# A change to a kernel

A Trainium2 kernel in raw Bass. Each change is traced through the code before it is run; then its result is given, and at the end why.

## The inputs

The reference program's inputs, by name, type and shape:

~~~text
L0_attn_x: float32 [1, 2048, 256]
L0_attn_Wq: float32 [256, 256]
L0_attn_bq: float32 [256]
L0_attn_Wk: float32 [256, 64]
L0_attn_bk: float32 [64]
L0_attn_Wv: float32 [256, 64]
L0_attn_bv: float32 [64]
L0_attn_Wo: float32 [256, 256]
L0_attn_bo: float32 [256]
L0_attn_alpha: float32 [16]
L0_ffn_w_gate_up: float32 [2048, 256]
L0_ffn_w_proj: float32 [256, 1024]
~~~

## The kernel

This version passes the check below. Parts that the changes do not touch are left out, as marked.

~~~python
import concourse.bass as bass
from concourse import mybir
from contextlib import ExitStack
import numpy as np
T, C = 2048, 256
HEADS, GROUPS, D = 16, 4, 16
RATIO = HEADS // GROUPS
F = 4 * C
BLK = 128
NBLK = T // BLK
CH = 512
NCH = T // CH
BPC = CH // BLK
KV = GROUPS * D
QK = C + KV
QKV = C + 2 * KV
QKH = HEADS + GROUPS
PARTS = 6
SPLIT = PARTS * D
ROWS = SPLIT + 3
HSTR = 100
LAG = 2
T_LEFT = [10, 8, 6, 4, 2]
PRING = 3
GW = 64
WPIECE = 512
WCOLS = (2 * F // 128) * C + (C // 128) * F
NPIECE = WCOLS // WPIECE
GU_PIECES = (2 * F // 128) * C // WPIECE
PIECE_PASS = [(2, 0), (2, 1), (2, 2)] + [(3, 0)] * 3 + [(3, 1)] * 3 + [(3, 2)] * 3
BOUND_OK = 40.0
TURN_AHEAD = [[1], []] + [[2, 3]] + [[p + 1] for p in range(3, NBLK // 2 - 1)] + [[]]
def attention_plan():
    steps = [(c, i, sb) for c in range(NCH) for i in range(RATIO) for sb in range(BPC * (c + 1))]
    plan = [("T", 0, k) for k in range(5)] + [("R", 0)]
    first = {}
    for n, (c, i, sb) in enumerate(steps):
        first.setdefault(c, n)
    last0 = first[1] - 1
    for n, (c, i, sb) in enumerate(steps):
        if n == first[c] and c > 0:
            plan.append(("R", c))
        plan.append(("S", n))
        if n >= LAG and n - LAG != last0 and n - LAG != last0 - 1:
            plan.append(("V", n - LAG))
        if n == last0:
            plan += [("V", n - 1), ("V", n)] + [("T", 1, k) for k in range(5)]
        elif 0 < c < NCH - 1:
            left = first[c + 1] - 1 - n
            if left in T_LEFT:
                plan.append(("T", c + 1, T_LEFT.index(left)))
        if c > 0 and n == first[c] + 15:
            plan.append(("O", c - 1))
        if c == NCH - 1 and n in (first[c] + 56, first[c] + 58, first[c] + 60):
            plan.append(("W", (n - first[c] - 56) // 2))
    for n in range(len(steps) - LAG, len(steps)):
        plan.append(("V", n))
    return steps, plan
def layer_kernel(nc, x_d, wq_d, bq_d, wk_d, bk_d, wv_d, bv_d, wo_d, bo_d, alpha_d, wgu_d, wp_d,
                 cos_d, sin_d, out_d):
    f32, bf16, f16, i32 = mybir.dt.float32, mybir.dt.bfloat16, mybir.dt.float16, mybir.dt.int32
    ALU, ACT, AX = mybir.AluOpType, mybir.ActivationFunctionType, mybir.AxisListType
    steps, plan = attention_plan()
    NSTEP = len(steps)
    x_v = x_d.rearrange("a (n p) c -> p (a n) c", p=BLK)
    out_v = out_d.rearrange("a (n p) c -> p (a n) c", p=BLK)
    cos_v = cos_d.rearrange("(n p) d -> p n d", p=BLK)
    sin_v = sin_d.rearrange("(n p) d -> p n d", p=BLK)
    wgu_v = wgu_d.rearrange("(r p) c -> p r c", p=128)
    wp_v = wp_d.rearrange("(r p) c -> p r c", p=128)
    ctx = ExitStack()
    with ctx:
        def sb(name, shape, dt):
            return ctx.enter_context(nc.sbuf_tensor(name, shape, dt))
        def sem(name):
            return ctx.enter_context(nc.semaphore(name))
        x = sb("x", [128, NBLK, C], f32)
        xh = sb("xh", [128, 2, T], f16)
        xl = sb("xl", [128, 2, T], f16)
        wqkv = sb("wqkv", [128, 2, QKV], f32)
        wo = sb("wo", [128, 2, C], f32)
        bqkv = sb("bqkv", [128, QKV], f32)
        brow = sb("brow", [128, QKV], bf16)
        bsel = sb("bsel", [128, 128], bf16)
        bo = sb("bo", [128, C], f32)
        alpha = sb("alpha", [128, HEADS], f32)
        cost = sb("cost", [128, NBLK, D], f32)
        sint = sb("sint", [128, NBLK, D], f32)
        qkv = sb("qkv", [128, NBLK * QKV], f32)
        qkv_v = qkv[:, :].rearrange("p (n c) -> p n c", c=QKV)
        wT = qkv[:, :].bitcast(bf16)
        wguT = wT[:, 0:2 * 2 * F].rearrange("p (a h) -> p a h", a=2)
        wpT = wT[:, 4 * F:4 * F + (F // 128) * C].rearrange("p (h c) -> p h c", c=C)
        vst = sb("vst", [128, NBLK, GROUPS, 2 * D], f32)
        qs = sb("qs", [128, BPC, QKH, HSTR], bf16)
        stacks = sb("stacks", [128, 3 * HEADS * CH], bf16)
        qst = stacks[:, 0:2 * HEADS * CH].rearrange("p (b h t) -> p b h t", b=2, h=HEADS)
        kst = stacks[:, 2 * HEADS * CH:3 * HEADS * CH].rearrange("p (g t) -> p g t", g=GROUPS)
        xT = stacks[:, HEADS * CH:2 * HEADS * CH].bitcast(f32).rearrange("p (a t) -> p a t", a=2)
        probs = sb("probs", [128, PRING * GROUPS * CH], f32)
        probs_v = probs[:, :].rearrange("p (r g t) -> p r g t", r=PRING, g=GROUPS)
        xn = probs[:, 0:NBLK * C].rearrange("p (n c) -> p n c", c=C)
        yraw = sb("yraw", [128, 2, CH], f32)
        ynum = sb("ynum", [128, 2, CH], f32)
        yden = sb("yden", [128, 2, CH], f32)
        ra = sb("ra", [128, BPC * QK], f32)
        rb = sb("rb", [128, BPC * QK], f32)
        w32 = sb("w32", [128, WPIECE], f32)
        wb = sb("wb", [128, WPIECE], bf16)
        wpos = sb("wpos", [128, WPIECE], bf16)
        wneg = sb("wneg", [128, WPIECE], bf16)
        wq = sb("wq", [128, WCOLS], bf16)
        identf = sb("identf", [128, 128], f32)
        identb = sb("identb", [128, 128], bf16)
        upneg = sb("upneg", [128, 128], f32)
        ones = sb("ones", [128, 1], f32)
        warm = sb("warm", [128, 1], f32)
        stats = sb("stats", [128, NBLK, 6], f32)
        mv = sb("mv", [128, NBLK, 2], f32)
        nmr = sb("nmr", [128, NBLK], f32)
        n2 = sb("n2", [128, BPC * QKH], f32)
        nva = sb("nva", [128, BPC * QKH], f32)
        nvb = sb("nvb", [128, BPC * QKH], f32)
        nvy = sb("nvy", [128, BPC * QKH], f32)
        rstd = sb("rstd", [128, NBLK], f32)
        gsum = sb("gsum", [128, WPIECE // GW], f32)
        gsc = sb("gsc", [128, WPIECE // GW], bf16)
# ... lines 128 to 131 left out
        bigf = sb("bigf", [128, 1], i32)
        NHT = F // 128
        HR = 6
        SS_BANK = 1
        DLAG = 4
        hparts = stacks[:, 0:HR * 3 * CH].rearrange("p (r k t) -> p r k t", r=HR, k=3)
        fr = probs[:, :].rearrange("p (n t) -> p n t", t=CH)
        silu, hbuf, res, sq, ssum = fr[:, 0:2, :], fr[:, 2:5, :], fr[:, 5:8, :], fr[:, 8:10, :], fr[:, 10:12, :]
        pp = ctx.enter_context(nc.psum_tensor("pp", [128, 8, 512], f32))
        def pair(slot):
            return pp[:, 2 * slot:2 * slot + 2, :]
        def pair16(slot):
            return pair(slot).rearrange("p b t -> p (b t)").bitcast(bf16)
        def acc(i):
            return pp[:, 6 + i % 2, :]
        x_in = [sem(f"x_in{c}") for c in range(NCH)]
        wqkv_in, small_in, wo_in, w_in = sem("wqkv_in"), sem("small_in"), sem("wo_in"), sem("w_in")
        ones_ready, const_ready = sem("ones_ready"), sem("const_ready")
        pool_step = sem("pool_step")
        dve_step = sem("dve_step")
        rstd_ready = sem("rstd_ready")
        xn_dve, xn_ready = sem("xn_dve"), sem("xn_ready")
        xT_psum = sem("xT_psum")
        xT_ready = sem("xT_ready")
        xh_ready = sem("xh_ready")
        xl_ready = sem("xl_ready")
        qkv_psum = sem("qkv_psum")
        qkv_ready = sem("qkv_ready")
        v_ready = sem("v_ready")
        bias_in, bias_ready = sem("bias_in"), sem("bias_ready")
        stack_ready = sem("stack_ready")
        turned = sem("turned")
        turned_out = sem("turned_out")
        turned_out_act = sem("turned_out_act")
        scores_ready = sem("scores_ready")
        probs_ready = sem("probs_ready")
        masked = sem("masked")
        values_done = sem("values_done")
        acc_out = sem("acc_out")
        y_in = [sem("y_in0"), sem("y_in1")]
# ... lines 172 to 190 left out
        ring = []
        users = []
        t_no = o_no = w_no = 0
        BY_ACT = [("T", c, k) for c in (0, 1) for k in (1, 3)]
        for e in plan:
            if e[0] == "S":
                for p in range(2):
                    users.append((("S", e[1], p), (probs_ready, 2 * e[1] + p + 1)))
            elif e[0] == "T":
                if e in BY_ACT:
                    users.append((e, (turned_out_act, BY_ACT.index(e) + 1)))
                else:
                    t_no += 1
                    users.append((e, (turned_out, t_no)))
            elif e[0] == "O":
                o_no += 1
                users.append((e, (o_out, o_no)))
            elif e[0] == "W":
                w_no += 1
                users.append((e, (w_turned_out, w_no)))
        SLOT = {u: k % 3 for k, (u, _) in enumerate(users)}
        FREED = {u: (users[k - 3][1] if k >= 3 else None) for k, (u, _) in enumerate(users)}
        MASKED = {}
        for n, (c, i, s) in enumerate(steps):
            if s >= BPC * c:
                MASKED[n] = len(MASKED) * 2 + 2
        LASTV = {}
        for n, (c, i, s) in enumerate(steps):
            LASTV[(c, i)] = n
        NT = 5
        PIECES = {(c, i): [] for c in range(NCH) for i in range(RATIO)}
        for k in range(NPIECE):
            PIECES[PIECE_PASS[k]].append(k)
        def offset(n):
            c, _, s = steps[n]
            return max(0, (s - BPC * c) * BLK)
        def turn_out(copy, c, k, src):
            if k == 0:
                return copy(kst[0:ROWS, :, CH * c:CH * (c + 1)].rearrange("p g (n t) -> p n g t", n=BPC),
                            src[0:ROWS, :].rearrange("p (n g t) -> p n g t", n=BPC, g=GROUPS))
            tb = k - 1
            return copy(qst[0:ROWS, c % 2, :, BLK * tb:BLK * (tb + 1)], src[0:ROWS, :].rearrange("p (h t) -> p h t", h=HEADS))
        @block.sync
        def _(sp):
            for c in range(NCH):
                sp.dma_start(x[:, BPC * c:BPC * (c + 1), :], x_v[:, BPC * c:BPC * (c + 1), :]).then_inc(x_in[c], 16)
            for u in range(2):
                for t in range(2):
                    i = 2 * t + u
                    sp.dma_start(wo[64 * u:64 * u + 64, t, :],
                                 wo_d.rearrange("(g i d) n -> i g d n", i=RATIO, d=D)[i]).then_inc(wo_in, 16)
            def load_weights(k):
                if k < GU_PIECES:
                    src = wgu_v[:, 2 * k:2 * k + 2, :]
                    dst = w32[:, :].rearrange("p (r c) -> p r c", c=C)
                else:
                    j = k - GU_PIECES
                    src = wp_v[:, j // 2, (j % 2) * WPIECE:(j % 2 + 1) * WPIECE]
                    dst = w32[:, :]
                sp.dma_start(dst, src).then_inc(w_in, 16)
            load_weights(0)
            for c in range(NCH):
                for i in range(RATIO):
                    for k in PIECES[(c, i)]:
                        if k + 1 < NPIECE:
                            sp.wait_ge(w_cast, k + 1)
                            load_weights(k + 1)
                    sp.wait_ge(acc_out, RATIO * c + i + 1)
                    if i == 0 and c:
                        sp.wait_ge(o_psum, c)
                    half = slice(64 * (i % 2), 64 * (i % 2) + 64)
                    sp.dma_start(ynum[half, i // 2, :], yraw[0:128:2, i % 2, :]).then_inc(y_in[i % 2], 16)
                    sp.dma_start(yden[half, i // 2, :], yraw[1:128:2, i % 2, :]).then_inc(y_in[i % 2], 16)
            for c in range(NCH):
                sp.wait_ge(final_ready, c + 1)
                sp.dma_start(out_v[:, BPC * c:BPC * (c + 1), :], x[:, BPC * c:BPC * (c + 1), :]).then_inc(out_done, 16)
            sp.wait_ge(out_done, 16 * NCH)
        @block.gpsimd
        def _(pool):
            steps_done = [0]
            def link(ins):
                steps_done[0] += 1
                ins.then_inc(pool_step, 1)
                pool.wait_ge(pool_step, steps_done[0])
            nc.gpsimd.memset(ones[:], 1.0).then_inc(ones_ready, 1)
            link(nc.gpsimd.memset(identf[:], 0.0))
            link(nc.gpsimd.affine_select(out=identf[:], in_=identf[:], compare_op=ALU.not_equal, fill=1.0, base=0,
                                         pattern=[[-1, 128]], channel_multiplier=1))
            nc.gpsimd.tensor_copy(identb[:], identf[:])
            link(nc.gpsimd.memset(upneg[:], 0.0))
            nc.gpsimd.affine_select(out=upneg[:], in_=upneg[:], compare_op=ALU.is_ge, fill=-3e38, base=0,
                                    pattern=[[-1, 128]], channel_multiplier=1)
            nc.gpsimd.memset(qs[:, :, HEADS:QKH, SPLIT:ROWS], 1.0)
            nc.gpsimd.memset(vst[:, :, :, 1:2 * D:2], 1.0).then_inc(const_ready, 1)
            pool.wait_ge(const_ready, 1)
            link(nc.gpsimd.memset(bsel[:], 0.0))
            for k in range(3):
                link(nc.gpsimd.memset(bsel[32 * k:32 * k + 1, :], 1.0))
            pool.wait_ge(bias_in, 16 * 3)
            link(nc.gpsimd.tensor_scalar(brow[0:96, :], bqkv[0:96, :], 1.0, None, ALU.mult))
            link(nc.gpsimd.tensor_tensor(bqkv[32:64, :], bqkv[32:64, :], brow[32:64, :], ALU.subtract))
            link(nc.gpsimd.tensor_tensor(bqkv[64:96, :], bqkv[64:96, :], brow[64:96, :], ALU.subtract))
            link(nc.gpsimd.tensor_scalar(brow[32:64, :], bqkv[32:64, :], 1.0, None, ALU.mult))
            link(nc.gpsimd.tensor_scalar(brow[64:96, :], bqkv[64:96, :], 1.0, None, ALU.mult))
            nc.gpsimd.tensor_tensor(brow[64:96, :], bqkv[64:96, :], brow[64:96, :], ALU.subtract).then_inc(bias_ready, 1)
            pool.wait_ge(bias_ready, 1)
            for c in range(1, NCH):
                pool.wait_ge(rstd_ready, 2)
                for b in range(BPC * c, BPC * (c + 1)):
                    nc.gpsimd.tensor_scalar(xn[:, b, :], x[:, b, :], rstd[:, b:b + 1], nmr[:, b:b + 1],
                                            ALU.mult, ALU.add).then_inc(xn_ready, 1)
            for c in range(NCH):
                pool.wait_ge(qkv_ready, BPC * (c + 1))
                nc.gpsimd.tensor_copy(
                    vst[:, BPC * c:BPC * (c + 1), :, 0:2 * D:2],
                    qkv_v[:, BPC * c:BPC * (c + 1), QK:QKV].rearrange("p n (g d) -> p n g d", g=GROUPS)).then_inc(v_ready, 1)
                cols = slice(CH * c, CH * (c + 1))
                pool.wait_ge(xh_ready, CH // (2 * BLK) * (c + 1))
                nc.gpsimd.tensor_tensor(xl[:, :, cols], xT[:, :, cols], xh[:, :, cols], ALU.subtract).then_inc(xl_ready, 1)
            for n, (c, i, s) in enumerate(steps):
                if n in MASKED:
                    off = offset(n)
                    for p in range(2):
                        pool.wait_ge(probs_ready, 2 * n + p + 1)
                        v = probs_v[:, n % PRING, 2 * p:2 * p + 2, off:off + BLK]
                        nc.gpsimd.affine_select(out=v, in_=v, compare_op=ALU.is_ge, fill=0.0, base=0,
                                                pattern=[[0, 2], [1, BLK]], channel_multiplier=-1).then_inc(masked, 1)
                if s == BPC * c + BPC - 1 and i == 0:
                    nc.gpsimd.tensor_tensor(x[:, BPC * c:BPC * (c + 1), :], x[:, BPC * c:BPC * (c + 1), :],
                                            bo[:, None, :].broadcast_to([128, BPC, C]), ALU.add).then_inc(xbo_ready, 1)
            for n in range(NCH * NHT):
                c, ht = divmod(n, NHT)
                pool.wait_ge(sq_ready, n + 1)
                if ht == 0:
                    if c >= 2:
                        pool.wait_ge(ss_psum, c - 1)
                    nc.gpsimd.tensor_copy(ssum[:, c % 2, :], sq[:, n % 2, :]).then_inc(ssum_ready, 1)
                else:
                    pool.wait_ge(ssum_ready, n)
                    nc.gpsimd.tensor_tensor(ssum[:, c % 2, :], ssum[:, c % 2, :], sq[:, n % 2, :],
                                            ALU.add).then_inc(ssum_ready, 1)
        @block.scalar
        def _(act):
            for dst, src, w in ((bqkv[:, 0:C], bq_d, C), (bqkv[:, C:QK], bk_d, KV), (bqkv[:, QK:QKV], bv_d, KV)):
                act.dma_start(dst, src[None, :].broadcast_to([128, w])).then_inc(bias_in, 16)
            act.dma_start(wqkv[:, :, 0:C], wq_d.rearrange("(a p) n -> p a n", p=128)).then_inc(wqkv_in, 16)
            act.dma_start(wqkv[:, :, C:QK], wk_d.rearrange("(a p) n -> p a n", p=128)).then_inc(wqkv_in, 16)
            act.dma_start(wqkv[:, :, QK:QKV], wv_d.rearrange("(a p) n -> p a n", p=128)).then_inc(wqkv_in, 16)
            for dst, src, w in ((bo[:, :], bo_d, C), (alpha[:, :], alpha_d, HEADS)):
                act.dma_start(dst, src[None, :].broadcast_to([128, w])).then_inc(small_in, 16)
            act.dma_start(cost[:, :, :], cos_v).then_inc(small_in, 16)
            act.dma_start(sint[:, :, :], sin_v).then_inc(small_in, 16)
            act.wait_ge(ones_ready, 1)
            nc.scalar.activation(warm[:, :], ones[:, :], ACT.Exp)
            def x_turned(pb):
                act.wait_ge(xT_psum, pb + 1)
                src = pp[:, pb % 2, :].rearrange("p (a t) -> p a t", a=2)
                cols = slice(2 * BLK * pb, 2 * BLK * (pb + 1))
                nc.scalar.copy(xT[:, :, cols], src).then_inc(xT_ready, 1)
                nc.scalar.copy(xh[:, :, cols], src).then_inc(xh_ready, 1)
            x_turned(0)
            for pb in range(NBLK // 2):
                for p in TURN_AHEAD[pb]:
                    x_turned(p)
                for b in (2 * pb, 2 * pb + 1):
                    act.wait_ge(qkv_psum, b + 1)
                    nc.scalar.copy(qkv_v[:, b, :], pp[:, 2 + b % 4, 0:QKV]).then_inc(qkv_ready, 1)
            def share_turned(c):
                for e in BY_ACT:
                    if e[1] == c:
                        if c == 1:
                            act.wait_ge(xl_ready, NCH)
                        act.wait_ge(turned, NT * c + e[2] + 1)
                        turn_out(nc.scalar.copy, c, e[2], pair16(SLOT[e])).then_inc(turned_out_act, 1)
            share_turned(0)
            for n in range(NSTEP):
                off = offset(n)
                if steps[n] == (1, 0, 0):
                    share_turned(1)
                if n >= PRING:
                    act.wait_ge(values_done, n - PRING + 1)
                for p in range(2):
                    act.wait_ge(scores_ready, 2 * n + p + 1)
                    nc.scalar.activation(probs_v[:, n % PRING, 2 * p:2 * p + 2, off:CH],
                                         pair(SLOT[("S", n, p)])[:, :, off:CH], ACT.Exp).then_inc(probs_ready, 1)
            act.wait_ge(values_done, NSTEP)
            N = NCH * NHT
            for n in range(N + 2):
                if n < N:
                    act.wait_ge(gate_psum, n + 1)
                    if n >= 2:
                        act.wait_ge(h_ready, n - 1)
                    nc.scalar.activation(silu[:, n % 2, :], pp[:, 2 * (n % 2), :], ACT.Silu).then_inc(silu_ready, 1)
                if 1 <= n <= N:
                    m = n - 1
                    act.wait_ge(h_ready, m + 1)
                    if m >= HR:
                        act.wait_ge(down_done, m - HR + 1)
                    nc.scalar.copy(hparts[:, m % HR, 0, :], hbuf[:, m % 3, :]).then_inc(h1_ready, 1)
                    if m >= 2:
                        act.wait_ge(ssum_ready, m - 1)
                    nc.scalar.activation(sq[:, m % 2, :], hbuf[:, m % 3, :], ACT.Square).then_inc(sq_ready, 1)
                if n >= 2:
                    m = n - 2
                    act.wait_ge(res_ready, m + 1)
                    nc.scalar.copy(hparts[:, m % HR, 1, :], res[:, m % 3, :]).then_inc(h2_ready, 1)
        @block.vector
        def _(dve):
            count = [0]
            def link(ins):
                count[0] += 1
                ins.then_inc(dve_step, 1)
                dve.wait_ge(dve_step, count[0])
            def rsqrt(y, v, a, b):
                link(nc.vector.tensor_single_scalar(b.bitcast(i32), v.bitcast(i32), 1, ALU.logical_shift_right))
                link(nc.vector.tensor_scalar(y.bitcast(i32), b.bitcast(i32), -1.0, float(0x5f3759df), ALU.mult, ALU.add))
                for _ in range(3):
                    link(nc.vector.tensor_tensor(a, y, y, ALU.mult))
                    link(nc.vector.scalar_tensor_tensor(out=b, in0=a, scalar=-0.5, in1=v, op0=ALU.mult, op1=ALU.mult))
                    link(nc.vector.scalar_tensor_tensor(out=y, in0=b, scalar=1.5, in1=y, op0=ALU.add, op1=ALU.mult))
            def statistics(b0, b1):
                for c in range(b0 // BPC, b1 // BPC):
                    dve.wait_ge(x_in[c], 16)
                    for b in range(BPC * c, BPC * (c + 1)):
                        ins = nc.vector.bn_stats(stats[:, b, :], x[:, b, :])
                link(ins)
                for b in range(b0, b1):
                    ins = nc.vector.bn_aggr(mv[:, b, :], stats[:, b, :])
                link(ins)
                link(nc.vector.tensor_scalar(n2[:, b0:b1], mv[:, b0:b1, 1], 1e-5, None, ALU.add))
                rsqrt(rstd[:, b0:b1], n2[:, b0:b1], nva[:, b0:b1], nvb[:, b0:b1])
                nc.vector.scalar_tensor_tensor(out=nmr[:, b0:b1], in0=mv[:, b0:b1, 0], scalar=-1.0, in1=rstd[:, b0:b1],
                                               op0=ALU.mult, op1=ALU.mult).then_inc(rstd_ready, 1)
# ... lines 424 to 436 left out
            NH = BPC * QKH
            def heads(t):
                return t[:, :].rearrange("p (n h d) -> p n h d", n=BPC, d=D)
            def flat(t):
                return t[:, :].rearrange("p (h d) -> p h d", d=D)
            def rope_a(c):
                rows = qkv_v[:, BPC * c:BPC * (c + 1), 0:QK]
                ra_n, rb_n = (t[:, :].rearrange("p (n c) -> p n c", n=BPC) for t in (ra, rb))
                if c == 0:
                    for b in range(BPC):
                        dve.wait_ge(qkv_ready, b + 1)
                        link(nc.vector.tensor_tensor(rb_n[:, b], rows[:, b], rows[:, b], ALU.mult))
                        link(nc.vector.tensor_reduce(n2[:, QKH * b:QKH * (b + 1)], flat(rb)[:, QKH * b:QKH * (b + 1)],
                                                     AX.X, ALU.add))
                else:
                    dve.wait_ge(qkv_ready, BPC * (c + 1))
                    link(nc.vector.tensor_tensor(rb_n, rows, rows, ALU.mult))
                    link(nc.vector.tensor_reduce(n2[:, 0:NH], flat(rb), AX.X, ALU.add))
# ... lines 455 to 465 left out
            def rope_b(c):
                b0 = BPC * c
                for tb in range(BPC):
                    sw = heads(ra)[:, tb].rearrange("p h (e o) -> p h e o", o=2)[:, :, :, ::-1]
                    ins = nc.vector.tensor_tensor(
                        heads(rb)[:, tb].rearrange("p h (e o) -> p h e o", o=2), sw,
                        sint[:, b0 + tb, :].rearrange("p (e o) -> p e o", o=2)[:, None, :, :].broadcast_to([128, QKH, D // 2, 2]),
                        ALU.mult)
                link(ins)
                link(nc.vector.tensor_tensor(heads(ra), heads(ra),
                                             cost[:, b0:b0 + BPC, None, :].broadcast_to([128, BPC, QKH, D]), ALU.mult))
                link(nc.vector.tensor_tensor(ra[:, :], ra[:, :], rb[:, :], ALU.add))
            def rope_c(c):
                if c:
                    dve.wait_ge(turned, NT * c)
                def slots(h0, h1, first, last, stride=1):
                    s = qs[:, :, h0:h1, 0:SPLIT].rearrange("p n h (s d) -> p n h s d", d=D)
                    return [s[:, :, :, k, :] for k in range(first, last + 1, stride)]
# ... lines 484 to 498 left out
            def quantise(k):
                G = WPIECE // GW
# ... lines 501 to 503 left out
                def g3(t):
                    return t.rearrange("p (g w) -> p g w", w=GW)
# ... lines 506 to 516 left out
                link(nc.vector.tensor_tensor(wneg[:, :], wpos[:, :], wb[:, :], ALU.subtract))
                nc.vector.tensor_tensor(wq[:, WPIECE * k:WPIECE * (k + 1)], wb[:, :], wneg[:, :], ALU.add).then_inc(w_quant, 1)
            def normalise(c, t):
                for k in range(2):
                    dve.wait_ge(y_in[k], 64 * c + 32 * (t + 1))
                link(nc.vector.reciprocal(yden[:, t, :], yden[:, t, :]))
                nc.vector.tensor_tensor(ynum[:, t, :], ynum[:, t, :], yden[:, t, :], ALU.mult).then_inc(y_ready, 1)
            def row_maxima(c):
# ... lines 525 to 537 left out
                            def then(ins):
                                ins.then_inc(rm_step, 1)
                                dve.wait_ge(rm_step, done.pop(0))
# ... lines 541 to 556 left out
                for tb in range(BPC):
                    dve.wait_ge(rm_turned, BPC * c + tb + 1)
                    turn_out(nc.vector.tensor_copy, c, tb + 1, pair16(2)).then_inc(rm_turned_out, 1)
            def inverse_rms(c):
                dve.wait_ge(ss_psum, c + 1)
                msq, inv, a, b = n2[:, 0:BPC], nvy[:, 0:BPC], nva[:, 0:BPC], nvb[:, 0:BPC]
                nc.vector.tensor_scalar(msq, pp[:, SS_BANK, 0:BPC], 1.0 / F, float(np.finfo(np.float32).eps),
                                        ALU.mult, ALU.add).then_inc(ss_out, 1)
                dve.wait_ge(ss_out, c + 1)
                rsqrt(inv, msq, a, b)
            def final(c):
                dve.wait_ge(down_done, NHT * (c + 1))
                for tb in range(BPC):
                    xb = x[:, BPC * c + tb, :]
                    ins = nc.vector.scalar_tensor_tensor(out=xb, in0=pp[:, 4 + tb, 0:C], scalar=nvy[:, tb:tb + 1],
                                                         in1=xb, op0=ALU.mult, op1=ALU.add)
                ins.then_inc(final_ready, 1)
            statistics(0, BPC)
            dve.wait_ge(rstd_ready, 1)
            for b in range(BPC):
                nc.vector.tensor_scalar(xn[:, b, :], x[:, b, :], rstd[:, b:b + 1], nmr[:, b:b + 1],
                                        ALU.mult, ALU.add).then_inc(xn_dve, 1)
            statistics(BPC, NBLK)
            dve.wait_ge(small_in, 16 * 4)
            guard()
            dve.wait_ge(const_ready, 1)
            rope_a(0)
            rope_b(0)
            rope_c(0)
            big = nc.vector.value_load(bigf[0:1, 0:1], min_val=0, max_val=1)
            for e in plan:
                if e[0] == "T":
                    _, c, k = e
                    if c == 1 and k == 0:
                        dve.wait_ge(xl_ready, NCH)
                    if e not in BY_ACT:
                        dve.wait_ge(turned, NT * c + k + 1)
                        turn_out(nc.vector.tensor_copy, c, k, pair16(SLOT[e])).then_inc(turned_out, 1)
                    if c == 1 and k == NT - 1:
                        normalise(0, 0)
                        normalise(0, 1)
                        rope_a(2)
                elif e[0] == "R":
                    c = e[1]
                    with nc.vector.If(big > 0):
                        row_maxima(c)
                elif e[0] == "S":
                    if e[1] == 0:
                        rope_a(1)
                elif e[0] == "O":
                    c = e[1]
                    dve.wait_ge(xbo_ready, c + 1)
# ... lines 609 to 621 left out
                elif e[0] == "V":
                    n = e[1]
                    c, i, s = steps[n]
                    if n == LASTV[(c, i)]:
                        dve.wait_ge(values_done, n + 1)
                        p = RATIO * c + i
                        if p >= 2:
# ... lines 629 to 647 left out
            N = NCH * NHT
            for n in range(N + 3):
                if n % NHT == 2 and n > NHT:
                    inverse_rms(n // NHT - 1)
                if n < N:
                    dve.wait_ge(silu_ready, n + 1)
                    dve.wait_ge(up_psum, n + 1)
                    if n >= 3:
                        dve.wait_ge(sq_ready, n - 2)
                        dve.wait_ge(res_ready, n - 2)
                    nc.vector.tensor_tensor(hbuf[:, n % 3, :], silu[:, n % 2, :], pp[:, 2 * (n % 2) + 1, :],
                                            ALU.mult).then_inc(h_ready, 1)
                if 1 <= n <= N:
# ... lines 661 to 668 left out
                    dve.wait_ge(h2_ready, m + 1)
                    nc.vector.tensor_tensor(hparts[:, m % HR, 2, :], res[:, m % 3, :], hparts[:, m % HR, 1, :],
                                            ALU.subtract).then_inc(h3_ready, 1)
                if n % NHT == 3 and n > NHT and n < N:
                    final(n // NHT - 1)
            final(NCH - 1)
        @block.tensor
        def _(pe):
            mm = nc.tensor.matmul
            def x_turn(pb):
                if pb >= 2:
                    pe.wait_ge(xh_ready, pb - 1)
                if 2 * pb < BPC:
                    pe.wait_ge(xn_dve, 2 * pb + 2)
                else:
                    pe.wait_ge(xn_ready, 2 * pb + 2 - BPC)
                for a in range(2):
                    for b in range(2):
                        ins = nc.tensor.transpose(pp[:, pb % 2, (2 * a + b) * BLK:(2 * a + b + 1) * BLK],
                                                  xn[:, 2 * pb + b, 128 * a:128 * (a + 1)], identf[:, :])
                ins.then_inc(xT_psum, 1)
            pe.wait_ge(const_ready, 1)
            x_turn(0)
            pe.wait_ge(wqkv_in, 48)
            for pb in range(NBLK // 2):
                for p in TURN_AHEAD[pb]:
                    x_turn(p)
                pe.wait_ge(xT_ready, pb + 1)
                for b in (2 * pb, 2 * pb + 1):
                    if b >= 4:
                        pe.wait_ge(qkv_ready, b - 3)
                    for a in range(2):
                        mm(pp[:, 2 + b % 4, 0:QKV], xT[:, a, BLK * b:BLK * (b + 1)], wqkv[:, a, :],
                           start=a == 0, stop=False)
                    if b == 0:
                        pe.wait_ge(bias_ready, 1)
                    ins = mm(pp[:, 2 + b % 4, 0:QKV], bsel[0:65, :], brow[0:65, :], start=False, stop=True)
                    ins.then_inc(qkv_psum, 1)
            pe.wait_ge(big_ready, 1)
            big = nc.tensor.value_load(bigf[0:1, 0:1], min_val=0, max_val=1)
            def turn(c, k, dst):
                for h in range(HEADS):
                    src = qs[:, h // GROUPS, HEADS + h % GROUPS, 0:ROWS] if k == 0 else qs[:, k - 1, h, 0:ROWS]
                    ins = nc.tensor.transpose(dst[0:ROWS, BLK * h:BLK * (h + 1)], src, identb[:, :])
                return ins
            def row_scores(c):
                base = c * HEADS * BPC
                with nc.tensor.Fori(0, GROUPS) as g:
                    with nc.tensor.Fori(0, RATIO) as i:
                        for tb in range(BPC):
                            width = CH * c + BLK * (tb + 1)
                            pe.wait_ge(rm_done, g * (RATIO * BPC) + i * BPC + (base + tb + 1))
                            for k in range(0, width, 512):
                                w = min(512, width - k)
                                ins = mm(pp[:, k // 512, 0:w],
                                         stacks[0:SPLIT, bass.ds((g * RATIO + i) * CH + ((c % 2) * HEADS * CH + BLK * tb), BLK)],
                                         stacks[0:SPLIT, bass.ds(g * T + (2 * HEADS * CH + k), w)],
                                         start=True, stop=True)
                            ins.then_inc(rm_scores, 1)
                pe.wait_ge(rm_written, base + HEADS * BPC)
                for tb in range(BPC):
                    if tb:
                        pe.wait_ge(rm_turned_out, BPC * c + tb)
                    turn(c, tb + 1, pair16(2)).then_inc(rm_turned, 1)
                pe.wait_ge(rm_turned_out, BPC * (c + 1))
            def out_projection(c, dst):
                pe.wait_ge(wo_in, 64)
                pe.wait_ge(y_ready, 2 * (c + 1))
                for tb in range(BPC):
                    for t in range(2):
                        ins = mm(dst[:, tb // 2, C * (tb % 2):C * (tb % 2 + 1)], ynum[:, t, BLK * tb:BLK * (tb + 1)],
                                 wo[:, t, :], start=t == 0, stop=t == 1)
                ins.then_inc(o_psum, 1)
            pe.wait_ge(xh_ready, NBLK // 2)
            pe.wait_ge(qkv_ready, NBLK)
            for e in plan:
                kind = e[0]
                if kind in "TOW":
                    if FREED[e]:
                        pe.wait_ge(*FREED[e])
                if kind == "T":
                    _, c, k = e
                    pe.wait_ge(stack_ready, c + 1)
                    turn(c, k, pair16(SLOT[e])).then_inc(turned, 1)
                elif kind == "R":
                    c = e[1]
                    pe.wait_ge(turned_out, sum(e not in BY_ACT for e in plan if e[0] == "T" and e[1] <= c))
                    if c < 2:
                        pe.wait_ge(turned_out_act, 2 * (c + 1))
                    with nc.tensor.If(big > 0):
                        if c:
                            n0 = min(n for n, st in enumerate(steps) if st[0] == c)
                            pe.wait_ge(probs_ready, 2 * n0)
                        row_scores(c)
                elif kind == "S":
                    n = e[1]
                    c, i, s = steps[n]
                    off = offset(n)
                    for p in range(2):
                        u = ("S", n, p)
                        if FREED[u]:
                            pe.wait_ge(*FREED[u])
                        for j in range(2):
                            g = 2 * p + j
                            ins = mm(pair(SLOT[u])[:, j, off:CH], kst[0:ROWS, g, BLK * s:BLK * (s + 1)],
                                     qst[0:ROWS, c % 2, RATIO * g + i, off:CH], start=True, stop=True)
                        ins.then_inc(scores_ready, 1)
                elif kind == "V":
                    n = e[1]
                    c, i, s = steps[n]
                    off = offset(n)
                    if s == 0:
                        if i == 0:
# ... lines 782 to 786 left out
                    else:
                        pe.wait_ge(probs_ready, 2 * n + 2)
                    for g in range(GROUPS):
                        ins = mm(acc(i)[32 * g:32 * g + 32, off:CH], vst[:, s, g, :], probs_v[:, n % PRING, g, off:CH],
                                 start=s == 0, stop=n == LASTV[(c, i)])
                    ins.then_inc(values_done, 1)
                elif kind == "O":
                    out_projection(e[1], pair(SLOT[e]))
                elif kind == "W":
# ... lines 796 to 806 left out
                    ins.then_inc(w_turned, 1)
            pe.wait_ge(probs_ready, 2 * NSTEP)
            pe.wait_ge(w_turned_out, 3)
            pe.wait_ge(xl_ready, NCH)
            def sum_squares(c):
                pe.wait_ge(ssum_ready, NHT * (c + 1))
                for tb in range(BPC):
                    ins = mm(pp[:, SS_BANK, tb:tb + 1], ssum[:, c % 2, BLK * tb:BLK * (tb + 1)], ones[:, :],
                             start=True, stop=True)
                ins.then_inc(ss_psum, 1)
# ... lines 817 to 856 left out
_INS = ["x", "Wq", "bq", "Wk", "bk", "Wv", "bv", "Wo", "bo", "alpha"]
def _rope_tables(np):
    f32 = np.float32
    inv = f32(1) / np.power(f32(10000), np.arange(0, D, 2, dtype=f32) / f32(D))
    freq = np.arange(T, dtype=f32)[:, None] * inv[None, :]
    cos, sin = np.cos(freq).astype(f32), np.sin(freq).astype(f32)
    return np.repeat(cos, 2, axis=1), np.stack([-sin, sin], axis=-1).reshape(T, D)
def kernel(**inputs):
# ... lines 865 to 872 left out
    for name, a in [(n, inputs[n]) for n in names] + [("cos", cos), ("sin", sin)]:
        a = _np.ascontiguousarray(a)
        arrays[f"in_{name}_dram"] = a
        args.append(nc.dram_tensor(f"in_{name}_dram", a.shape, _mybir.dt.from_np(a.dtype), kind="ExternalInput").ap())
    out = nc.dram_tensor("out_0_dram", (1, T, C), _mybir.dt.float32, kind="ExternalOutput").ap()
# ... lines 878 to 881 left out
~~~

## The check

Each version is built for the chip and then run in the instruction-level simulator with its race detector on. The run must end, and the outputs must be finite and agree with the reference within bounds. A version can fail by a data race, a semaphore race, a deadlock, NaN or inf, wrong values, a read of memory that it has not written, or a refusal by the build. The simulator fills memory that was never written with NaN and refuses most reads of bytes that still belong to an earlier tile.

## Change 1, to the kernel above

~~~diff
--- before.py
+++ after.py
@@ -29,7 +29,10 @@
 GU_PIECES = (2 * F // 128) * C // WPIECE
 PIECE_PASS = [(2, 0), (2, 1), (2, 2)] + [(3, 0)] * 3 + [(3, 1)] * 3 + [(3, 2)] * 3
 BOUND_OK = 40.0
-TURN_AHEAD = [[1], []] + [[2, 3]] + [[p + 1] for p in range(3, NBLK // 2 - 1)] + [[]]
+TURN_AHEAD = [[1], [], [2, 3], []]
+EARLY = len(TURN_AHEAD)
+PAIR_AFTER = {1: ("X", 4), 2: ("Q", 4), 4: ("X", 5), 5: ("Q", 5), 7: ("X", 6), 8: ("Q", 6), 10: ("X", 7), 11: ("Q", 7)}
+LATE_ROWS = {8: 2, 15: 3}
 def attention_plan():
     steps = [(c, i, sb) for c in range(NCH) for i in range(RATIO) for sb in range(BPC * (c + 1))]
     plan = [("T", 0, k) for k in range(5)] + [("R", 0)]
@@ -41,6 +44,8 @@
         if n == first[c] and c > 0:
             plan.append(("R", c))
         plan.append(("S", n))
+        if n in PAIR_AFTER:
+            plan.append(PAIR_AFTER[n])
         if n >= LAG and n - LAG != last0 and n - LAG != last0 - 1:
             plan.append(("V", n - LAG))
         if n == last0:
@@ -202,6 +207,10 @@
                 else:
                     t_no += 1
                     users.append((e, (turned_out, t_no)))
+            elif e[0] == "X":
+                users.append((e, (xh_ready, e[1] + 1)))
+            elif e[0] == "Q":
+                users.append((e, (qkv_ready, 2 * (e[1] + 1))))
             elif e[0] == "O":
                 o_no += 1
                 users.append((e, (o_out, o_no)))
@@ -299,7 +308,7 @@
                 for b in range(BPC * c, BPC * (c + 1)):
                     nc.gpsimd.tensor_scalar(xn[:, b, :], x[:, b, :], rstd[:, b:b + 1], nmr[:, b:b + 1],
                                             ALU.mult, ALU.add).then_inc(xn_ready, 1)
-            for c in range(NCH):
+            def late_rows(c):
                 pool.wait_ge(qkv_ready, BPC * (c + 1))
                 nc.gpsimd.tensor_copy(
                     vst[:, BPC * c:BPC * (c + 1), :, 0:2 * D:2],
@@ -307,6 +316,8 @@
                 cols = slice(CH * c, CH * (c + 1))
                 pool.wait_ge(xh_ready, CH // (2 * BLK) * (c + 1))
                 nc.gpsimd.tensor_tensor(xl[:, :, cols], xT[:, :, cols], xh[:, :, cols], ALU.subtract).then_inc(xl_ready, 1)
+            late_rows(0)
+            late_rows(1)
             for n, (c, i, s) in enumerate(steps):
                 if n in MASKED:
                     off = offset(n)
@@ -315,6 +326,8 @@
                         v = probs_v[:, n % PRING, 2 * p:2 * p + 2, off:off + BLK]
                         nc.gpsimd.affine_select(out=v, in_=v, compare_op=ALU.is_ge, fill=0.0, base=0,
                                                 pattern=[[0, 2], [1, BLK]], channel_multiplier=-1).then_inc(masked, 1)
+                if n in LATE_ROWS:
+                    late_rows(LATE_ROWS[n])
                 if s == BPC * c + BPC - 1 and i == 0:
                     nc.gpsimd.tensor_tensor(x[:, BPC * c:BPC * (c + 1), :], x[:, BPC * c:BPC * (c + 1), :],
                                             bo[:, None, :].broadcast_to([128, BPC, C]), ALU.add).then_inc(xbo_ready, 1)
@@ -342,37 +355,41 @@
             act.dma_start(sint[:, :, :], sin_v).then_inc(small_in, 16)
             act.wait_ge(ones_ready, 1)
             nc.scalar.activation(warm[:, :], ones[:, :], ACT.Exp)
-            def x_turned(pb):
+            def x_turned(pb, src):
                 act.wait_ge(xT_psum, pb + 1)
-                src = pp[:, pb % 2, :].rearrange("p (a t) -> p a t", a=2)
+                src = src.rearrange("p (a t) -> p a t", a=2)
                 cols = slice(2 * BLK * pb, 2 * BLK * (pb + 1))
                 nc.scalar.copy(xT[:, :, cols], src).then_inc(xT_ready, 1)
                 nc.scalar.copy(xh[:, :, cols], src).then_inc(xh_ready, 1)
-            x_turned(0)
-            for pb in range(NBLK // 2):
+            def qkv_rows(b, src):
+                act.wait_ge(qkv_psum, b + 1)
+                nc.scalar.copy(qkv_v[:, b, :], src).then_inc(qkv_ready, 1)
+            x_turned(0, pp[:, 0, :])
+            for pb in range(EARLY):
                 for p in TURN_AHEAD[pb]:
-                    x_turned(p)
+                    x_turned(p, pp[:, p % 2, :])
                 for b in (2 * pb, 2 * pb + 1):
-                    act.wait_ge(qkv_psum, b + 1)
-                    nc.scalar.copy(qkv_v[:, b, :], pp[:, 2 + b % 4, 0:QKV]).then_inc(qkv_ready, 1)
-            def share_turned(c):
-                for e in BY_ACT:
-                    if e[1] == c:
-                        if c == 1:
-                            act.wait_ge(xl_ready, NCH)
-                        act.wait_ge(turned, NT * c + e[2] + 1)
-                        turn_out(nc.scalar.copy, c, e[2], pair16(SLOT[e])).then_inc(turned_out_act, 1)
-            share_turned(0)
-            for n in range(NSTEP):
-                off = offset(n)
-                if steps[n] == (1, 0, 0):
-                    share_turned(1)
-                if n >= PRING:
-                    act.wait_ge(values_done, n - PRING + 1)
-                for p in range(2):
-                    act.wait_ge(scores_ready, 2 * n + p + 1)
-                    nc.scalar.activation(probs_v[:, n % PRING, 2 * p:2 * p + 2, off:CH],
-                                         pair(SLOT[("S", n, p)])[:, :, off:CH], ACT.Exp).then_inc(probs_ready, 1)
+                    qkv_rows(b, pp[:, 2 + b % 4, 0:QKV])
+            for e in plan:
+                if e[0] == "X":
+                    x_turned(e[1], pair(SLOT[e])[:, 0, :])
+                elif e[0] == "Q":
+                    for k in range(2):
+                        qkv_rows(2 * e[1] + k, pair(SLOT[e])[:, k, 0:QKV])
+                elif e in BY_ACT:
+                    if e[1] == 1:
+                        act.wait_ge(xl_ready, NCH)
+                    act.wait_ge(turned, NT * e[1] + e[2] + 1)
+                    turn_out(nc.scalar.copy, e[1], e[2], pair16(SLOT[e])).then_inc(turned_out_act, 1)
+                elif e[0] == "S":
+                    n = e[1]
+                    off = offset(n)
+                    if n >= PRING:
+                        act.wait_ge(values_done, n - PRING + 1)
+                    for p in range(2):
+                        act.wait_ge(scores_ready, 2 * n + p + 1)
+                        nc.scalar.activation(probs_v[:, n % PRING, 2 * p:2 * p + 2, off:CH],
+                                             pair(SLOT[("S", n, p)])[:, :, off:CH], ACT.Exp).then_inc(probs_ready, 1)
             act.wait_ge(values_done, NSTEP)
             N = NCH * NHT
             for n in range(N + 2):
@@ -675,35 +692,42 @@
         @block.tensor
         def _(pe):
             mm = nc.tensor.matmul
-            def x_turn(pb):
-                if pb >= 2:
-                    pe.wait_ge(xh_ready, pb - 1)
+            def x_turn(pb, dst):
                 if 2 * pb < BPC:
                     pe.wait_ge(xn_dve, 2 * pb + 2)
                 else:
                     pe.wait_ge(xn_ready, 2 * pb + 2 - BPC)
                 for a in range(2):
                     for b in range(2):
-                        ins = nc.tensor.transpose(pp[:, pb % 2, (2 * a + b) * BLK:(2 * a + b + 1) * BLK],
+                        ins = nc.tensor.transpose(dst[:, (2 * a + b) * BLK:(2 * a + b + 1) * BLK],
                                                   xn[:, 2 * pb + b, 128 * a:128 * (a + 1)], identf[:, :])
                 ins.then_inc(xT_psum, 1)
+            def qkv_block(b, dst):
+                for a in range(2):
+                    mm(dst, xT[:, a, BLK * b:BLK * (b + 1)], wqkv[:, a, :], start=a == 0, stop=False)
+            def qkv_bias(dst):
+                mm(dst, bsel[0:65, :], brow[0:65, :], start=False, stop=True).then_inc(qkv_psum, 1)
+            def qkv_bank(b):
+                return pp[:, 2 + b % 4, 0:QKV]
             pe.wait_ge(const_ready, 1)
-            x_turn(0)
+            x_turn(0, pp[:, 0, :])
             pe.wait_ge(wqkv_in, 48)
-            for pb in range(NBLK // 2):
+            for pb in range(EARLY):
                 for p in TURN_AHEAD[pb]:
-                    x_turn(p)
+                    if p >= 2:
+                        pe.wait_ge(xh_ready, p - 1)
+                    x_turn(p, pp[:, p % 2, :])
                 pe.wait_ge(xT_ready, pb + 1)
                 for b in (2 * pb, 2 * pb + 1):
                     if b >= 4:
                         pe.wait_ge(qkv_ready, b - 3)
-                    for a in range(2):
-                        mm(pp[:, 2 + b % 4, 0:QKV], xT[:, a, BLK * b:BLK * (b + 1)], wqkv[:, a, :],
-                           start=a == 0, stop=False)
-                    if b == 0:
-                        pe.wait_ge(bias_ready, 1)
-                    ins = mm(pp[:, 2 + b % 4, 0:QKV], bsel[0:65, :], brow[0:65, :], start=False, stop=True)
-                    ins.then_inc(qkv_psum, 1)
+                    qkv_block(b, qkv_bank(b))
+                    if b >= 4:
+                        qkv_bias(qkv_bank(b))
+                if pb == 1:
+                    pe.wait_ge(bias_ready, 1)
+                    for b in range(4):
+                        qkv_bias(qkv_bank(b))
             pe.wait_ge(big_ready, 1)
             big = nc.tensor.value_load(bigf[0:1, 0:1], min_val=0, max_val=1)
             def turn(c, k, dst):
@@ -739,17 +763,25 @@
                         ins = mm(dst[:, tb // 2, C * (tb % 2):C * (tb % 2 + 1)], ynum[:, t, BLK * tb:BLK * (tb + 1)],
                                  wo[:, t, :], start=t == 0, stop=t == 1)
                 ins.then_inc(o_psum, 1)
-            pe.wait_ge(xh_ready, NBLK // 2)
-            pe.wait_ge(qkv_ready, NBLK)
+            pe.wait_ge(xh_ready, EARLY)
+            pe.wait_ge(qkv_ready, 2 * EARLY)
             for e in plan:
                 kind = e[0]
-                if kind in "TOW":
+                if kind in "TOWXQ":
                     if FREED[e]:
                         pe.wait_ge(*FREED[e])
                 if kind == "T":
                     _, c, k = e
                     pe.wait_ge(stack_ready, c + 1)
                     turn(c, k, pair16(SLOT[e])).then_inc(turned, 1)
+                elif kind == "X":
+                    x_turn(e[1], pair(SLOT[e])[:, 0, :])
+                elif kind == "Q":
+                    pe.wait_ge(xT_ready, e[1] + 1)
+                    for k in range(2):
+                        dst = pair(SLOT[e])[:, k, 0:QKV]
+                        qkv_block(2 * e[1] + k, dst)
+                        qkv_bias(dst)
                 elif kind == "R":
                     c = e[1]
                     pe.wait_ge(turned_out, sum(e not in BY_ACT for e in plan if e[0] == "T" and e[1] <= c))
~~~

### Trace

1. The diff, hunk by hunk.
 - Constants: `TURN_AHEAD` shrinks to four entries and `EARLY` = 4. `PAIR_AFTER` places X4..X7 and Q4..Q7 after steps 1, 2, 4, 5, 7, 8, 10, 11. `LATE_ROWS` is {8: 2, 15: 3}.
 - Plan: X and Q entries enter after the matching S.
 - Users: X is released by `xh_ready`, Q by `qkv_ready`. Slots cover PSUM banks 0 to 5.
 - Pool: `late_rows(0)` and `late_rows(1)` come first, then 2 and 3 inside the mask loop. They touch `vst`, `xl`, `xT`, `xh`.
 - Scalar: early loop of four pairs, then a walk over the plan. It touches `xT`, `xh`, `qkv`, `probs`.
 - Tensor: `x_turn` with a destination, `qkv_block`, `qkv_bias`, bias for blocks 0 to 3 after pair 1, and waits lowered to `EARLY` and `2 * EARLY`.
 - Tensor plan: X transposes from `xn`; Q multiplies `xT` by `wqkv`.

2. Early loop, banks. Pair 0 opens groups in banks 2 and 3, pair 1 in banks 4 and 5. The four bias matmuls then close them. Each group has its own bank, so no start flag clears another group's written-bits. Block 4 reuses bank 2 and waits `qkv_ready` 1; block 7 waits 4. The x turns use banks 0 and 1; turns 2 and 3 wait `xh_ready` 1 and 2. The PE waits `xh_ready` 4 and `qkv_ready` 8 before the plan, which covers all early readers. This place is sound.

3. Slots. Users 0..4 are T(0,0..4), 5 and 6 are S0, 7 and 8 are S1, 9 is X4, 10 and 11 are S2, 12 is Q4, 13 and 14 are S3, 15 and 16 are S4, 17 is X5. X4 gets slot 0 and is freed by user 6, which is `probs_ready` 2. Q4 gets slot 0 and is freed by X4 at `xh_ready` 5. S4 p0 is freed by Q4 at `qkv_ready` 10. Count for Q4: eight early rows plus two gives 10, which agrees with `2 * (e[1] + 1)`. PSUM reuse is guarded.

4. Can the engines wait in a ring? ACT order is S0, S1, X4, S2, Q4, S3. S3 waits `values_done` 1; on the PE, V0 follows Q4, and Q4 waits `xT_ready` 5 from the ACT's X4, which is earlier there. Pool at n=8 waits `qkv_ready` 12, met by Q5 after S5; by then the PE has only needed V up to 2, hence masks before 8. Pool at n=15 waits 16 and `xh_ready` 8, met by Q7 after S11. T(1,0) then waits `xl_ready` 4, which follows mask 15, and mask 15 needs only `probs_ready` 32. No cycle shows.

5. Lifetime of `xT`. It lies in `stacks` columns 8192 to 16383, which is `qst` with b=1. Chunk 0 scores read b=0. Writes into b=1 come from T(1,1..4), behind `xl_ready` 4, both on DVE (k=0 waits before) and ACT. `xl_ready` 4 itself implies all of `qkv_ready` 16, so the Q matmuls have read it. That closes the `xT` question outside the partly hidden `row_maxima`.

6. Lifetime of `xn`, now read during attention. The declaration is `xn = probs[:, 0:NBLK * C]`, 4096 fp32 columns, with block b at 256b. The view `probs_v` is `"p (r g t)"` with r=3, g=4, t=512, so ring slot r begins at column 2048r.
 - Slot 0: columns 0..2047, `xn` blocks 0..7.
 - Slot 1: columns 2048..4095, `xn` blocks 8..15.
 - Slot 2: columns 4096..6143, no `xn`.
 The late pairs 4..7 read exactly blocks 8..15, all in slot 1. Does anything write slot 1 before they are read?

7. Step n=1 is (0, 0, 1) with `offset` 128. Its ACT instruction writes `probs_v[:, 1, 0:2, 128:512]`, columns 2176..2559 and 2688..3071; the p=1 half writes 3200..3583 and 3712..4095. X4 reads blocks 8 and 9, columns 2048..2559. Overlap: 2176..2559.

8. Is the pair ordered? On the PE, S1 issues its matmuls and raises `scores_ready` to 3 and 4, then comes X4. X4 waits `probs_ready` 2 (from S0) and `xn_ready` 2*4+2-4 = 6. Neither depends on S1's Exp. On ACT, step 1 waits only `scores_ready` 3 and 4, since n=1 is below `PRING`. Those increments precede X4 on the PE, so they do not prove X4 has read. The ACT's own X4 wait on `xT_psum` 5 comes after the Exp. Nothing orders the Exp write with the transpose read.

9. Was this covered before? The old PE waits `xh_ready, NBLK // 2` and `qkv_ready, NBLK` stood before every plan matmul, so all eight turns had finished before a score existed. They are now 4 and 8, which protect only blocks 0..7, that is slot 0. For n=0 the Exp therefore remains safe; for n=1 it does not.

10. Later pairs. V1 follows S3 and waits on the probabilities of step 1, so when X5 runs after S4, both Exp instructions of step 1 have finished. X5 reads blocks 10 and 11, columns 2560..3071, of which 2688..3071 hold exponentials. Its rows are wrong on every schedule, and step 4 writes slot 1 again with offset 0 from s=0. X6 and X7 likewise read probabilities. The values would be finite but wrong even if X4 happened to win its race.

11. Pool's own `xn` writes for blocks 8..15 raise `xn_ready` 5..12. The printed early PE waits reach only `xn_ready` 4, so step 1's Exp has no printed wait on these writes either. Hidden lines of `guard` or the rope parts might add one; the finding in step 8 does not need it.

12. Ranking. The certain corruption at X5 would give wrong values, but it comes after the unordered pair of S1's Exp write and X4's PE read of `xn` blocks 8 and 9. A race detector meets that pair first, and no printed semaphore closes it. PSUM slots, waits and the `xT` overlay look correct. The forecast is a data race in SBUF.

Verdict before the run: it fails with a data race (chance of passing: 3 in 100).

### Result

The version failed with a data race.

~~~text
RaceCondition: Single-core race (core 0)
WRITE(probs) without proper synchronization with prior op WRITE(probs) which is Pool instruction #28, but this WRITE is only synchronized with Pool instructions through #27.
Prior Instruction I-188 :  PL TensorScalarPtr wait:S[rstd_ready]>=2 out=[dt.float32@probs_set+2048:[[6144, 128], [1, 256]]] in=[dt.float32@x_set+2048:[[4096, 128], [1, 256]], dt.float32@rstd_set+8:[[16, 128], [1, 1]], dt.float32@nmr_set+8:[[16, 128], [1, 1]]] op0=AluOpType.mult reverse0=False op1=AluOpType.add reverse1=False apply_transpose=False is_tensor_scalar_addr=False is_scalar_tensor_tensor=False is_tensor_tensor_scan=False negate_second_output=False  update:S[xn_ready]++1
Current Instruction I-618 : ACT Activation wait:S[scores_ready]>=3 out=[dt.float32@probs_set+2176:[[6144, 128], [512, 2], [1, 384]]] in=[dt.float32@pp_set+1152:[[4096, 128], [512, 2], [1, 384]], 0, 1, 0] func=ActivationFunctionType.Exp  update:S[probs_ready]++1
~~~

## Trying a fix

Step 11 found it, with steps 6 to 8: Pool's #28 writes `xn` block 8 at probs+2048, and step 1's Exp writes from 2176 knowing Pool only through #27. `wq`, likely unwritten before pass (2, 0), can hold blocks 8 to 15 until their turns.

~~~diff
--- before.py
+++ after.py
@@ -105,5 +105,5 @@
         probs = sb("probs", [128, PRING * GROUPS * CH], f32)
         probs_v = probs[:, :].rearrange("p (r g t) -> p r g t", r=PRING, g=GROUPS)
-        xn = probs[:, 0:NBLK * C].rearrange("p (n c) -> p n c", c=C)
+        xn = probs[:, 0:2 * EARLY * C].rearrange("p (n c) -> p n c", c=C)
         yraw = sb("yraw", [128, 2, CH], f32)
         ynum = sb("ynum", [128, 2, CH], f32)
@@ -116,4 +116,7 @@
         wneg = sb("wneg", [128, WPIECE], bf16)
         wq = sb("wq", [128, WCOLS], bf16)
+        xn_late = wq[:, 0:2 * (NBLK - 2 * EARLY) * C].bitcast(f32).rearrange("p (n c) -> p n c", c=C)
+        def xn_block(b):
+            return xn[:, b, :] if b < 2 * EARLY else xn_late[:, b - 2 * EARLY, :]
         identf = sb("identf", [128, 128], f32)
         identb = sb("identb", [128, 128], bf16)
@@ -307,5 +310,5 @@
                 pool.wait_ge(rstd_ready, 2)
                 for b in range(BPC * c, BPC * (c + 1)):
-                    nc.gpsimd.tensor_scalar(xn[:, b, :], x[:, b, :], rstd[:, b:b + 1], nmr[:, b:b + 1],
+                    nc.gpsimd.tensor_scalar(xn_block(b), x[:, b, :], rstd[:, b:b + 1], nmr[:, b:b + 1],
                                             ALU.mult, ALU.add).then_inc(xn_ready, 1)
             def late_rows(c):
@@ -701,5 +704,5 @@
                     for b in range(2):
                         ins = nc.tensor.transpose(dst[:, (2 * a + b) * BLK:(2 * a + b + 1) * BLK],
-                                                  xn[:, 2 * pb + b, 128 * a:128 * (a + 1)], identf[:, :])
+                                                  xn_block(2 * pb + b)[:, 128 * a:128 * (a + 1)], identf[:, :])
                 ins.then_inc(xT_psum, 1)
             def qkv_block(b, dst):
~~~

The late rows leave the probability ring and take 4096 of the 6144 bf16 columns of `wq`, with no new allocation. DVE waits `values_done` 16 at the end of chunk 0, after X7 on the PE, so a `quantise` in pass (2, 0) comes after every late read. The risk lies in left-out lines: an earlier writer of `wq`, another reader of `xn`, or a `v_ready` wait that expects all chunks. That risk looks modest. Chance of passing: 83 in 100.

The patched version passed the check.

The pass bears out the forecast. The patch cures the fault: late rows no longer share bytes with the ring, and no wait was added or loosened, so the late turns still stand among the scores. It gives up only early freedom of the first 4096 columns of `wq`, which nothing else may write until the late turns have read them. That `wq` had no earlier writer and `xn` no other reader were guesses at left-out lines; the run found no conflict. The patched version was not run on a chip.

## Why change 1 failed

Two writes to the same bytes by different engines need an order that the waits prove; order on a third engine carries over only as far as that engine itself waited. Before the change, the PE's wait on `xh_ready` for all eight turns stood before every score, and so implied every Pool write of `xn`.

A chip could be harmed. The Trainium skill's architecture overview says engines run in parallel unless a semaphore stands between them. A late Pool write spoils probabilities, and an early Exp spoils rows not yet transposed (not run). The deciding rule comes from the code's waits and the message.

The trace in hindsight. The forecast of a data race was right. Steps 6 to 9 decided it, and step 11 described the reported pair.

Step 10 gives a false reason at "of which 2688..3071 hold exponentials". X5 waits `xn_ready` 8, and Pool's write of block 10 or 11 is unordered with step 1's Exp, so it may land after it. Its conclusion, "Its rows are wrong on every schedule", still stands for another reason. Pool's `affine_select` for step 1 comes after those writes in Pool's order and zeroes part of columns 2688..2815, which belong to block 10. V1 stands before X5 on the PE and reads the masked probabilities. Its wait on `masked` is likely in lines left out, since the passing kernel would race without it.

Step 12 is false at "A race detector meets that pair first". The message names Pool's write of block 8 against the Exp, not X4's read.

The patched version moves blocks 8 to 15 out of `probs`, so it lacks the X5 fault too. Its pass supports steps 2 to 5 in the simulator. Step 11's doubt about hidden waits is settled: none ordered this pair.

To carry over. When a change delays readers of a buffer that shares bytes with another, or lowers a wait that kept the two apart, lay both views out in columns and check every write of the new owner against the old owner's writes as well as its reads, using the waits as they now stand.
